# A change to a kernel

A Trainium2 kernel in Tile for eight cores. Each change is traced through the code before it is run; then its result is given, and at the end why.

## The inputs

From the reference program:

~~~python
kernel_name = 'mk_adaln_d1_jaxref_r4_bf691c'
~~~

The reference program's inputs, by name, type and shape, before any split over the cores:

~~~text
L0_attn_x: bfloat16 [8, 1024, 256]
L0_attn_ln_w: bfloat16 [256]
L0_attn_ln_b: bfloat16 [256]
L0_attn_in_proj_w: bfloat16 [256, 1312]
L0_attn_conv_w: bfloat16 [768, 4]
L0_attn_conv_b: bfloat16 [768]
L0_attn_dt_bias: bfloat16 [32]
L0_attn_A_log: bfloat16 [32]
L0_attn_D_skip: bfloat16 [32]
L0_attn_rms_w: bfloat16 [512]
L0_attn_out_proj_w: bfloat16 [512, 256]
L0_attn_mlp_w1: bfloat16 [256, 1024]
L0_attn_mlp_b1: bfloat16 [1024]
L0_attn_mlp_w2: bfloat16 [1024, 256]
L0_attn_mlp_b2: bfloat16 [256]
L0_ffn_w1_w: bfloat16 [1024, 256]
L0_ffn_w1_s: bfloat16 [1024]
L0_ffn_w2_w: bfloat16 [1024, 256]
L0_ffn_w2_s: bfloat16 [1024]
L0_ffn_h1_w: bfloat16 [1024, 1024]
L0_ffn_h1_s: bfloat16 [1024]
L0_ffn_h2_w: bfloat16 [1024, 1024]
L0_ffn_h2_s: bfloat16 [1024]
L0_ffn_w3_w: bfloat16 [256, 1024]
L0_ffn_w3_s: bfloat16 [256]
L0_c: bfloat16 [8, 256]
L0_wmod: bfloat16 [256, 1536]
~~~

## The kernel

This version passes the check below.

~~~python
import numpy as np
import ml_dtypes
from concourse import mybir
BF = mybir.dt.bfloat16
F32 = mybir.dt.float32
ACT = mybir.ActivationFunctionType
OP = mybir.AluOpType
G8 = [list(range(8))]
ALL = ("core_a", "core_b", "hbm")
BLK = (1, 2, 2, 2, 1)
NB = len(BLK)
TI = tuple(sum(BLK[:b]) for b in range(NB))
def input_shard_spec():
    return {
        "L0_attn_x": (ALL, None, None),
        "L0_c": (ALL, None),
        "L0_ffn_w1_w": (ALL, None),
        "L0_ffn_w2_w": (ALL, None),
        "L0_ffn_h1_w": (ALL, None),
        "L0_ffn_h2_w": (ALL, None),
        "L0_ffn_w3_w": (ALL, None),
    }
def _consts():
    k = np.arange(128)
    kk, ii = k[:, None], k[None, :]
    half = (kk // 64) == (ii // 64)
    ident = kk == ii
    tri64 = (kk <= ii) & half
    after = kk > ii
    ones = np.ones((128, 128), bool)
    first = np.broadcast_to(kk < 64, (128, 128))
    after1 = (kk > ii) & (kk < 64)
    ind = np.repeat(kk % 8 == np.arange(8)[None, :], 128, axis=1)
    gm = (kk % 64) <= np.arange(64)[None, :]
    c16 = np.concatenate([np.asarray(a, np.float32) for a in
                          (ident, tri64, after, ones, first, after1, ind, gm)], axis=1)
    s = (k // 8) % 4
    negb = -(s % 2).astype(np.float32)
    mv = (s < 2).astype(np.float32)
    c32 = np.stack([negb, mv, 1 - mv, mv - 1, mv], axis=1).astype(np.float32)
    return c16.astype(ml_dtypes.bfloat16), c32
def kernel(tc, ins, outs):
    nc = tc.nc
    out = outs[0]
    x_d = ins["L0_attn_x"]
    cst = tc.alloc_tile_pool(name="cst", bufs=1)
    wk = tc.alloc_tile_pool(name="wk", bufs=2)
    wk1 = tc.alloc_tile_pool(name="wk1", bufs=1)
    pd = tc.alloc_tile_pool(name="pd", bufs=2, space=_psum())
    pf = tc.alloc_tile_pool(name="pf", bufs=3, space=_psum())
    ps = tc.alloc_tile_pool(name="ps", bufs=3, space=_psum())
    def T(shape, dt, name, tag=None):
        return cst.tile(shape, dt, name=name, tag=tag or name)
    def bc(ap, axis, n):
        a = ap.unsqueeze(axis)
        shp = list(a.shape)
        shp[axis] = n
        return a.to_broadcast(shp)
    xs = T([128, 8, 256], BF, "xs")
    xv = x_d[0].rearrange("(i p) d -> p i d", p=128)
    nc.sync.dma_start(xs[:, 0:1, :], xv[:, 0:1, :])
    crow = T([128, 2], BF, "crow")
    nc.scalar.dma_start(crow[:], ins["L0_c"][:, :].rearrange("o (k p) -> p (o k)", p=128))
    wmod = T([128, 2, 1536], BF, "wmod", "x1")
    wmv = ins["L0_wmod"][:, :].rearrange("(k p) n -> p k n", p=128)
    nc.sync.dma_start(wmod[:, :, 0:512], wmv[:, :, 0:512])
    c16n, c32n = _consts()
    c16_d = nc.inline_tensor(c16n, name="c16_const")
    c32_d = nc.inline_tensor(c32n, name="c32_const")
    c16 = T([128, 1856], BF, "c16")
    c32 = T([128, 5], F32, "c32")
    nc.scalar.dma_start(c16[:, 0:768], c16_d[:, 0:768])
    ident = c16[:, 0:128]
    tri64, after, ones, first, after1 = (c16[:, 128 * j:128 * j + 128] for j in range(1, 6))
    ind = c16[:, 768:1792].rearrange("p (h i) -> p h i", h=8)
    gm = c16[:, 1792:1856]
    R_LW, R_LB, R_CB, R_RMS, R_B1, R_S1, R_S2, R_H1, R_H2 = 0, 2, 4, 10, 14, 22, 30, 38, 46
    nrow = 54
    rows = T([64, 128], BF, "rows")
    def rowload(eng, key, r0, n):
        eng.dma_start(rows[r0:r0 + n, :], ins[key][:].rearrange("(r c) -> r c", c=128))
    def rowb(key, n, name, eng):
        t = T([128, n], BF, name)
        eng.dma_start(t[:], ins[key][:].unsqueeze(0).to_broadcast([128, n]))
        return t
    w_in = T([128, 2, 1312], BF, "w_in")
    w_iv = ins["L0_attn_in_proj_w"][:, :].rearrange("(k p) n -> p k n", p=128)
    nc.sync.dma_start(w_in[:, :, 512:1312], w_iv[:, :, 512:1312])
    rowload(nc.gpsimd, "L0_attn_ln_w", R_LW, 2)
    rowload(nc.gpsimd, "L0_attn_ln_b", R_LB, 2)
    rowload(nc.gpsimd, "L0_attn_conv_b", R_CB, 6)
    dtb = rowb("L0_attn_dt_bias", 32, "dtb", nc.gpsimd)
    alog = rowb("L0_attn_A_log", 32, "alog", nc.gpsimd)
    cwr = T([6, 128, 4], BF, "cwr")
    nc.sync.dma_start(cwr[:], ins["L0_attn_conv_w"][:, :].rearrange("(r c) k -> r c k", c=128))
    nat = T([128, 2, 1024], BF, "nat", "x2")
    nat1 = wk1.tile([128, 2, 256], BF, name="nat1", tag="g2")
    nat3 = wk1.tile([32, 1024], BF, name="nat3", tag="hg")
    nc.sync.dma_start(nat1[:, 0, :], ins["L0_ffn_w1_w"][:, :])
    nc.sync.dma_start(nat1[:, 1, :], ins["L0_ffn_w2_w"][:, :])
    nc.sync.dma_start(nat[:, 0, :], ins["L0_ffn_h1_w"][:, :])
    nc.sync.dma_start(nat[:, 1, :], ins["L0_ffn_h2_w"][:, :])
    nc.sync.dma_start(nat3[:], ins["L0_ffn_w3_w"][:, :])
    nc.sync.dma_start(xs[:, 1:3, :], xv[:, 1:3, :])
    nc.sync.dma_start(c16[:, 768:1856], c16_d[:, 768:1856])
    nc.sync.dma_start(c32[:], c32_d[:, :])
    nc.sync.dma_start(w_in[:, :, 0:512], w_iv[:, :, 0:512])
    dsk = T([4, 8], BF, "dsk")
    nc.sync.dma_start(dsk[:], ins["L0_attn_D_skip"][:].rearrange("(r c) -> r c", c=8))
    rowload(nc.sync, "L0_attn_rms_w", R_RMS, 4)
    for key, r0 in (("L0_attn_mlp_b1", R_B1), ("L0_ffn_w1_s", R_S1),
                    ("L0_ffn_w2_s", R_S2), ("L0_ffn_h1_s", R_H1), ("L0_ffn_h2_s", R_H2)):
        rowload(nc.sync, key, r0, 8)
    nc.sync.dma_start(wmod[:, :, 512:1536], wmv[:, :, 512:1536])
    b2r = rowb("L0_attn_mlp_b2", 256, "b2r", nc.sync)
    s3r = rowb("L0_ffn_w3_s", 256, "s3r", nc.sync)
    wo = T([128, 4, 256], BF, "wo")
    nc.sync.dma_start(wo[:], ins["L0_attn_out_proj_w"][:, :].rearrange("(k p) n -> p k n", p=128))
    m1 = T([128, 2, 1024], BF, "m1")
    nc.sync.dma_start(m1[:], ins["L0_attn_mlp_w1"][:, :].rearrange("(k p) n -> p k n", p=128))
    m2 = T([128, 8, 256], BF, "m2")
    nc.sync.dma_start(m2[:], ins["L0_attn_mlp_w2"][:, :].rearrange("(k p) n -> p k n", p=128))
    nc.sync.dma_start(xs[:, 3:8, :], xv[:, 3:8, :])
    cols = T([128, 64], F32, "cols")
    kcol = T([128, 32], F32, "kcol")
    modb = T([128, 5, 256], BF, "modb")
    gbf = T([128, 256], F32, "gbf")
    gw = T([128, 256], F32, "gw")
    gab2 = T([128, 256], BF, "gab2")
    mcol = T([128, 8], F32, "mcol")
    hres = T([128, 8, 256], BF, "hres")
    xn1 = T([128, 8, 256], BF, "xn1")
    XT = T([128, 2, 1024], BF, "XT")
    dtv = T([128, 8, 32], F32, "dtv")
    dah = T([128, 8, 4, 4, 8], BF, "dah")
    dal = T([128, 8, 4, 4, 8], BF, "dal")
    S = T([128, 512], BF, "S")
    dD = T([128, 4, 128], BF, "dD")
    dC = T([128, 6, 4, 128], BF, "dC")
    Ar = T([128, 32], F32, "Ar")
    cT = T([128, 2], BF, "cT")
    cB = T([128, 2, 128], BF, "cB")
    xpad = []
    for i in range(2):
        t = T([128, 16, 96], BF, f"xpad{i}")
        nc.vector.memset(t[:], 0.0)
        xpad.append(t)
    nh = T([128, 2], F32, "nh")
    nc.vector.memset(nh[:], -0.5)
    def rstd_of(mv, n, name):
        r = wk.tile([128, 2], F32, name=name + "r")
        v = wk.tile([128, 2], F32, name=name + "v")
        nc.gpsimd.tensor_scalar(v[:, 0:n], mv, 1e-5, None, op0=OP.add)
        nc.gpsimd.tensor_tensor(r[:, 0:n], v[:, 0:n], nh[:, 0:n], op=OP.pow)
        return r
    def ln_stats(src, n, name):
        st = wk.tile([128, 2, 6], F32, name=name + "st")
        mv = wk.tile([128, 2, 2], F32, name=name + "mv")
        for i in range(n):
            nc.vector.bn_stats(st[:, i, :], src[:, i, :])
            nc.vector.bn_aggr(mv[:, i, :], st[:, i, :])
        return mv, rstd_of(mv[:, 0:n, 1], n, name)
    def ln_apply(dst, src, n, stats):
        mv, r = stats
        for i in range(n):
            nc.vector.tensor_scalar(dst[:, i, :], src[:, i, :], mv[:, i, 0:1], r[:, i:i + 1],
                                    op0=OP.subtract, op1=OP.mult)
    def layernorm(dst, src, n, name):
        ln_apply(dst, src, n, ln_stats(src, n, name))
    def to_channels(dst, src, n, scale, bias, act=False):
        for k in range(2):
            tp = ps.tile([128, 2, 128], BF, name="tp", tag="sm")
            for i in range(n):
                nc.tensor.transpose(tp[:, i, :], src[:, i, 128 * k:128 * k + 128], ident)
            tv = tp[:, 0:n, :].rearrange("p a b -> p (a b)")
            if act:
                nc.scalar.activation(dst(k), tv, ACT.Identity, scale=scale(k), bias=bias(k))
            else:
                nc.vector.tensor_scalar(dst(k), tv, scale(k), bias(k), op0=OP.mult, op1=OP.add)
    def tap(m, k):
        return kcol[:, 8 + 6 * k + m:9 + 6 * k + m]
    def lnw(k):
        return cols[:, R_LW + k:R_LW + k + 1]
    def lnb(k):
        return cols[:, R_LB + k:R_LB + k + 1]
    def mod_rows(j):
        mp = pf.tile([128, 2, 256], F32, name="mp", tag="ff")
        for kt in range(2):
            nc.tensor.matmul(mp[:].rearrange("p a b -> p (a b)"), lhsT=cB[:, kt, :],
                             rhs=wmod[:, kt, 512 * j:512 * j + 512], start=kt == 0, stop=kt == 1)
        return mp
    def clampgate(dst, src):
        mg = wk.tile([128, 256], F32, name="mg", tag="ot")
        nc.vector.tensor_scalar(mg[:], src, -1.0, 0.25, op0=OP.mult, op1=OP.max)
        nc.vector.tensor_tensor(mg[:], mg[:], src, op=OP.max)
        sg = wk.tile([128, 256], F32, name="sg", tag="ot")
        nc.vector.tensor_scalar(sg[:], src, 0.0, 2.0, op0=OP.is_ge, op1=OP.mult)
        nc.vector.scalar_tensor_tensor(dst, sg[:], -1.0, mg[:], op0=OP.add, op1=OP.mult)
    def prep0():
        nc.scalar.activation(cT[:], crow[:], ACT.Silu)
        nc.vector.tensor_copy(cB[:], bc(cT[:], 2, 128))
        return mod_rows(0)
    def prep1():
        rps = ps.tile([128, 64], BF, name="rps", tag="sm")
        nc.tensor.transpose(rps[:, 0:10], rows[0:10, :], ident[0:10, 0:10])
        nc.vector.tensor_copy(cols[:, 0:10], rps[:, 0:10])
        kps = ps.tile([128, 64], BF, name="kps", tag="sm")
        for k in range(4):
            nc.tensor.transpose(kps[:, 8 + 6 * k:14 + 6 * k], cwr[:, :, k], ident[0:6, 0:6])
        nc.vector.tensor_copy(kcol[:, 8:32], kps[:, 8:32])
    def taps(ms, put):
        for m in ms:
            for k in range(4):
                put(dC[:, m, k, :], ident, tap(m, k))
    def on_act(o, i, sc):
        nc.scalar.activation(o, i, ACT.Copy, scale=sc)
    def on_dve(o, i, sc):
        nc.vector.tensor_scalar(o, i, sc, None, op0=OP.mult)
    def on_pool(o, i, sc):
        nc.gpsimd.tensor_scalar(o, i, sc, None, op0=OP.mult)
    def prep2():
        rps = ps.tile([128, 64], BF, name="rps", tag="sm")
        nc.tensor.transpose(rps[:, 0:nrow], rows[0:nrow, :], ident[0:nrow, 0:nrow])
        nc.vector.tensor_copy(cols[:, 10:nrow], rps[:, 10:nrow])
        dsk16 = T([4, 8, 16], BF, "dsk16")
        nc.vector.tensor_copy(dsk16[:], bc(dsk[:], 2, 16))
        kps = ps.tile([128, 64], BF, name="kps", tag="sm")
        nc.tensor.transpose(kps[:, 0:4], dsk16[:].rearrange("p a b -> p (a b)"), ident[0:4, 0:4])
        nc.vector.tensor_copy(kcol[:, 0:4], kps[:, 0:4])
        for t in range(4):
            on_dve(dD[:, t, :], ident, kcol[:, t:t + 1])
    def prep3():
        mp1, mp2 = mod_rows(1), mod_rows(2)
        yield
        clampgate(modb[:, 2, :], mp1[:, 0, :])
        nc.vector.tensor_copy(modb[:, 3, :], mp1[:, 1, :])
        nc.vector.tensor_scalar(modb[:, 4, :], mp2[:, 0, :], 1.0, None, op0=OP.add)
        nc.gpsimd.tensor_tensor(gab2[:], modb[:, 2, :], b2r[:], op=OP.mult)
        yield
        mps = ps.tile([128, 8], BF, name="mps", tag="sm")
        for k in range(2):
            nc.tensor.transpose(mps[:, 2 * k:2 * k + 1], modb[0:1, 3, 128 * k:128 * k + 128], ident[0:1, 0:1])
            nc.tensor.transpose(mps[:, 4 + 2 * k:5 + 2 * k], modb[0:1, 4, 128 * k:128 * k + 128], ident[0:1, 0:1])
        nc.vector.tensor_copy(mcol[:, 0:8:2], mps[:, 0:8:2])
        clampgate(gbf[:], mp2[:, 1, :])
        nc.gpsimd.tensor_tensor(gw[:], gbf[:], s3r[:], op=OP.mult)
        yield
    mineA = wk1.tile([128, 2, 2, 128], BF, name="mineA", tag="a")
    mineB = T([128, 2, 8, 128], BF, "mineB", "x3")
    mineC = T([128, 8, 32], BF, "mineC")
    gA = T([128, 8, 512], BF, "gA")
    gB1 = T([128, 8, 1024], BF, "gB1")
    gB2 = T([128, 8, 1024], BF, "gB2")
    gC = T([128, 8, 256], BF, "gC")
    def gather(*pairs):
        with tc.collective(replica_groups=G8, shared_outs=[d[:] for d, _ in pairs], sems=len(pairs)) as cc:
            for (dst, src), recv in zip(pairs, cc.sems):
                cc.remote_dma_broadcast_einops(dst[:], src, remote_sem=recv, repeat="R p f -> S p R f")
            for (dst, src), recv in zip(pairs, cc.sems):
                cc.wait_inc(recv, 16, acquire=[dst[:]])
    def weights():
        ta = pf.tile([128, 4, 128], BF, name="ta", tag="ff")
        for w in range(2):
            for k in range(2):
                nc.tensor.transpose(ta[:, 2 * w + k, :], nat1[:, w, 128 * k:128 * k + 128], ident)
        nc.scalar.copy(mineA[:].rearrange("p a b c -> p (a b) c"), ta[:])
        yield
        for w in range(2):
            tb = pf.tile([128, 8, 128], BF, name="tb", tag="ff")
            for k in range(8):
                nc.tensor.transpose(tb[:, k, :], nat[:, w, 128 * k:128 * k + 128], ident)
            nc.scalar.copy(mineB[:, w, :, :], tb[:])
            yield
        tcp = pf.tile([128, 8, 32], BF, name="tcp", tag="ff")
        for k in range(8):
            nc.tensor.transpose(tcp[:, k, :], nat3[:, 128 * k:128 * k + 128], ident[0:32, 0:32])
        nc.scalar.copy(mineC[:], tcp[:])
        gather((gA, mineA[:].rearrange("p a b c -> p (a b c)")),
               (gB1, mineB[:, 0, :, :].rearrange("p b c -> p (b c)")),
               (gB2, mineB[:, 1, :, :].rearrange("p b c -> p (b c)")),
               (gC, mineC[:].rearrange("p b c -> p (b c)")))
    def A1(mt, kt):
        return gA[:, mt, 128 * kt:128 * kt + 128]
    def A2(mt, kt):
        return gA[:, mt, 256 + 128 * kt:256 + 128 * kt + 128]
    w3r = gC[:].rearrange("p r (k o) -> p k r o", k=8)
    EX = [dict() for _ in range(NB)]
    def norms(b):
        n, i0 = BLK[b], TI[b]
        hn = wk.tile([128, 2, 256], BF, name="hn")
        st = ln_stats(xs[:, i0:i0 + n, :], n, "la")
        yield
        ln_apply(hn, xs[:, i0:i0 + n, :], n, st)
        mp = EX[b].pop("mp", None)
        if mp is not None:
            nc.vector.scalar_tensor_tensor(hn[:, 0, :], mp[:, 1, :], 1.0, hn[:, 0, :], op0=OP.add, op1=OP.mult)
            nc.vector.tensor_tensor(hres[:, 0, :], hn[:, 0, :], mp[:, 0, :], op=OP.add)
        else:
            nc.vector.tensor_tensor(hn[:, 0:n], hn[:, 0:n], bc(modb[:, 1, :], 1, n), op=OP.mult)
            nc.vector.tensor_tensor(hres[:, i0:i0 + n, :], hn[:, 0:n], bc(modb[:, 0, :], 1, n), op=OP.add)
        hm = wk.tile([128, 2, 256], BF, name="hm")
        st = ln_stats(hres[:, i0:i0 + n, :], n, "lb")
        yield
        ln_apply(hm, hres[:, i0:i0 + n, :], n, st)
        to_channels(lambda k: XT[:, k, 128 * i0:128 * (i0 + n)], hm, n, lnw, lnb)
        dps = ps.tile([128, 2, 32], F32, name="dps", tag="sm")
        for i in range(n):
            for k in range(2):
                nc.tensor.matmul(dps[:, i, :], lhsT=XT[:, k, 128 * (i0 + i):128 * (i0 + i) + 128],
                                 rhs=w_in[:, k, 1280:1312], start=k == 0, stop=k == 1)
        nc.vector.tensor_tensor(dtv[:, i0:i0 + n, :], dps[:, 0:n], bc(dtb[:], 1, n), op=OP.add)
        yield
    def softplus(i0, i1):
        n = i1 - i0
        nc.scalar.activation(dtv[:, i0:i1, :], dtv[:, i0:i1, :], ACT.Softplus)
        ve = nc.vector
        da = wk1.tile([128, 2, 32], F32, name="da")
        ve.tensor_tensor(da[:, 0:n], dtv[:, i0:i1, :], bc(Ar[:], 1, n), op=OP.mult)
        ve.tensor_scalar(da[:, 0:n], da[:, 0:n], -87.0, None, op0=OP.max)
        for i in range(n):
            dav = bc(da[:, i, :].rearrange("p (r q) -> p r q", q=8), 2, 4)
            ve.tensor_copy(dah[:, i0 + i], dav)
            ve.tensor_tensor(dal[:, i0 + i], dav, dah[:, i0 + i], op=OP.subtract)
    def pre(b):
        n, i0 = BLK[b], TI[b]
        cs = ps.tile([128, 2, 128], F32, name="cs", tag="sm")
        for i in range(n):
            nc.tensor.matmul(cs[:, i, :], lhsT=dah[:, i0 + i].rearrange("p r s q -> p (r s q)"), rhs=tri64,
                             start=True, stop=False)
            nc.tensor.matmul(cs[:, i, :], lhsT=dal[:, i0 + i].rearrange("p r s q -> p (r s q)"), rhs=tri64,
                             start=False, stop=True)
        chi = wk1.tile([128, 2, 128], BF, name="chi")
        nc.vector.tensor_copy(chi[:, 0:n], cs[:, 0:n])
        W = wk1.tile([128, 2, 128], BF, name="W")
        nc.vector.scalar_tensor_tensor(W[:, 0:n], chi[:, 0:n], c32[:, 0:1], cs[:, 0:n], op0=OP.mult, op1=OP.add)
        LT = wk.tile([128, 2, 128], BF, name="LT")
        nc.vector.tensor_scalar(LT[:, 0:n], W[:, 0:n], c32[:, 3:4], c32[:, 4:5], op0=OP.mult, op1=OP.add)
        V = wk1.tile([128, 2, 128], BF, name="V")
        nc.vector.tensor_scalar(V[:, 0:n], W[:, 0:n], c32[:, 1:2], c32[:, 2:3], op0=OP.mult, op1=OP.add)
        Rr = []
        for i in range(n):
            R = wk.tile([128, 8, 128], BF, name="Rr")
            nc.vector.tensor_tensor(R[:], bc(V[:, i, :], 1, 8), ind, op=OP.mult)
            Rr.append(R)
        EX[b].update(LT=LT, Rr=Rr)
    def exps(b):
        n, i0 = BLK[b], TI[b]
        e = EX[b]
        LT = e["LT"]
        cu = ps.tile([128, 2, 5, 32], F32, name="cu", tag="sm")
        for j, lw in enumerate((tri64, after, ones, first, after1)):
            for src, st in ((dah, True), (dal, False)):
                nc.tensor.matmul(cu[:, 0:n, j, :].rearrange("p n (r q) -> p n r q", q=8), lhsT=lw,
                                 rhs=src[:, i0:i0 + n, :, 0, :], start=st, stop=not st)
        ed = wk.tile([128, 2, 5, 32], F32, name="ed")
        nc.scalar.activation(ed[:, 0:n].rearrange("p n a b -> p (n a b)"),
                             cu[:, 0:n].rearrange("p n a b -> p (n a b)"), ACT.Exp)
        e["ed"] = ed
        e["MT"] = [[] for _ in range(n)]
        yield
        for i in range(n):
            for r in range(0, 4, 2):
                MT = wk.tile([128, 16, 64], BF, name="MT", bufs=4)
                df = [pd.tile([128, 512], F32, name=f"df{rr}", tag="diff") for rr in range(2)]
                for rr in range(2):
                    q0 = 32 * (r + rr)
                    for jh in range(2):
                        nc.tensor.matmul(
                            df[rr][64 * jh:64 * jh + 64, :], lhsT=LT[q0:q0 + 32, i, 64 * jh:64 * jh + 64],
                            rhs=e["Rr"][i][q0:q0 + 32, :, 64 * jh:64 * jh + 64],
                            start=True, stop=True, tile_position=(q0, 64 * jh))
                for rr in range(2):
                    nc.scalar.activation(MT[:, 8 * rr:8 * rr + 8, :].rearrange("p h i -> p (h i)"), df[rr][:], ACT.Exp)
                e["MT"][i].append(MT)
                yield
    def clamp(b):
        for i in range(BLK[b]):
            for MT in EX[b]["MT"][i]:
                nc.vector.tensor_scalar(MT[:], MT[:], 1.0, None, op0=OP.min)
    def inproj(b):
        n, i0 = BLK[b], TI[b]
        tb = 128 * n
        xpre = wk.tile([128, 6, 4 + 256], BF, name="xpre")
        if b == 0:
            nc.vector.memset(xpre[:, :, 0:4], 0.0)
        else:
            pt = 128 * BLK[b - 1]
            nc.gpsimd.tensor_copy(xpre[:, :, 0:4], EX[b - 1]["xpre"][:, :, pt:pt + 4])
        EX[b]["xpre"] = xpre
        for m in (4, 0, 2):
            mmp = pf.tile([128, 2, 256], F32, name="mmp", tag="ff")
            for j in range(2):
                for k in range(2):
                    nc.tensor.matmul(mmp[:, j, 0:tb], lhsT=w_in[:, k, 512 + 128 * (m + j):640 + 128 * (m + j)],
                                     rhs=XT[:, k, 128 * i0:128 * i0 + tb], start=k == 0, stop=k == 1)
            nc.scalar.copy(xpre[:, m:m + 2, 4:4 + tb], mmp[:, :, 0:tb])
            yield
    def conv(b):
        n, i0 = BLK[b], TI[b]
        tb = 128 * n
        e = EX[b]
        xpre = e["xpre"]
        xc = wk.tile([128, 6, 256], BF, name="xc")
        zs = wk.tile([128, 4, 256], BF, name="zs")
        e["xc"], e["zs"] = xc, zs
        for m in (4, 0, 2):
            cp = pf.tile([128, 2, 256], F32, name="mmp", tag="ff")
            for j in range(2):
                for k in range(4):
                    nc.tensor.matmul(cp[:, j, 0:tb], lhsT=dC[:, m + j, k, :], rhs=xpre[:, m + j, 1 + k:1 + k + tb],
                                     start=k == 0, stop=k == 3)
            for j in range(2):
                nc.scalar.activation(xc[:, m + j, 0:tb], cp[:, j, 0:tb], ACT.Silu,
                                     bias=cols[:, R_CB + m + j:R_CB + m + j + 1])
            yield
        for m in range(0, 4, 2):
            mmp = pf.tile([128, 2, 256], F32, name="mmp", tag="ff")
            for j in range(2):
                for k in range(2):
                    nc.tensor.matmul(mmp[:, j, 0:tb], lhsT=w_in[:, k, 128 * (m + j):128 + 128 * (m + j)],
                                     rhs=XT[:, k, 128 * i0:128 * i0 + tb], start=k == 0, stop=k == 1)
            nc.scalar.activation(zs[:, m:m + 2, 0:tb], mmp[:, :, 0:tb], ACT.Silu)
            yield
    def scan_a(b, i):
        e = EX[b]
        xc = e["xc"]
        if True:
            c = TI[b] + i
            t0 = 128 * i
            hs = [slice(t0, t0 + 64), slice(t0 + 64, t0 + 128)]
            xp = ps.tile([128, 5, 128], BF, name="xp", tag="sm")
            for t in range(4):
                nc.tensor.transpose(xp[:, t, :], xc[:, t, t0:t0 + 128], ident)
            nc.tensor.transpose(xp[:, 4, :], xc[:, 4, t0:t0 + 128], ident)
            xq = xpad[c % 2]
            xqw = xq[:].rearrange("p h (a e) -> p h a e", a=2)[:, :, :, 0:16]
            nc.vector.tensor_tensor(xqw, xp[:, 0:4, :].rearrange("p t (h a e) -> p (t h) a e", a=2, e=16),
                                    bc(dtv[:, c, :].rearrange("p (h a) -> p h a", a=2), 3, 16), op=OP.mult)
            Bt = wk.tile([128, 128], BF, name="Bt")
            nc.vector.tensor_copy(Bt[:], xp[:, 4, :])
            gp = ps.tile([128, 128], F32, name="gp", tag="sm")
            for jh in range(2):
                nc.tensor.matmul(gp[64 * jh:64 * jh + 64, 0:64], lhsT=xc[:, 4, hs[jh]], rhs=xc[:, 5, hs[jh]],
                                 start=True, stop=True, tile_position=(0, 64 * jh), skip_group_check=True)
            nc.tensor.matmul(gp[0:64, 64:128], lhsT=xc[:, 4, hs[0]], rhs=xc[:, 5, hs[1]],
                             start=True, stop=True, tile_position=(0, 0), skip_group_check=True)
            GT = wk.tile([128, 64], BF, name="GT")
            nc.vector.tensor_tensor(GT[:], gp[:, 0:64], gm, op=OP.mult)
            GO = wk.tile([64, 64], BF, name="GO")
            nc.vector.tensor_copy(GO[:], gp[0:64, 64:128])
            e["ch", i] = dict(xq=xq, xqw=xqw, Bt=Bt, GT=GT, GO=GO)
    def scan_p(b, i):
        e = EX[b]
        ed = e["ed"]
        h = e["ch", i]
        xqw = h["xqw"]
        if True:
            c = TI[b] + i
            def edh(j, p=128):
                return bc(ed[0:p, i, j, :].rearrange("p (h a) -> p h a", a=2), 3, 16)
            S1 = Sd = xd = None
            if c < 7:
                xd = wk.tile([128, 16, 2, 16], BF, name="xd")
                nc.gpsimd.tensor_tensor(xd[:], xqw, edh(1), op=OP.mult)
            xv = wk.tile([64, 16, 2, 16], BF, name="xv")
            nc.gpsimd.tensor_tensor(xv[:], xqw[0:64], edh(4, 64), op=OP.mult)
            if c > 0:
                S1 = wk.tile([128, 512], BF, name="S1")
                nc.gpsimd.tensor_tensor(S1[:].rearrange("p (h e) -> p h e", e=16),
                                        S[:].rearrange("p (h e) -> p h e", e=16), bc(ed[:, i, 3, :], 2, 16), op=OP.mult)
            if 0 < c < 7:
                Sd = wk.tile([128, 32, 16], F32, name="Sd", bufs=1)
                nc.gpsimd.tensor_tensor(Sd[:], S[:].rearrange("p (h e) -> p h e", e=16),
                                        bc(ed[:, i, 2, :], 2, 16), op=OP.mult)
            h.update(S1=S1, Sd=Sd, xd=xd, xv=xv)
    def scan_m(b, i):
        GT = EX[b]["ch", i]["GT"]
        for MT in EX[b]["MT"][i]:
            nc.vector.tensor_tensor(MT[:], MT[:], bc(GT[:], 1, 16), op=OP.mult)
    def scan_b(b, i):
        e = EX[b]
        xc, ed = e["xc"], e["ed"]
        h = e["ch", i]
        S1, Sd, xd, xv, Bt, GO = h["S1"], h["Sd"], h["xd"], h["xv"], h["Bt"], h["GO"]
        if True:
            c = TI[b] + i
            t0 = 128 * i
            hs = [slice(t0, t0 + 64), slice(t0 + 64, t0 + 128)]
            yop = ps.tile([128, 512], F32, name="yop", tag="sm")
            lo_p = 0 if c > 0 else 64
            if c > 0:
                nc.tensor.matmul(yop[0:64, :], lhsT=xc[:, 5, hs[0]], rhs=S[:], start=True, stop=True,
                                 tile_position=(0, 0))
                nc.tensor.matmul(yop[64:128, :], lhsT=xc[:, 5, hs[1]], rhs=S1[:], start=True, stop=False,
                                 tile_position=(0, 64))
            nc.tensor.matmul(yop[64:128, :], lhsT=GO[:], rhs=xv[:].rearrange("p h a e -> p (h a e)"),
                             start=c == 0, stop=True, tile_position=(0, 64))
            yo = wk.tile([128, 32, 16], BF, name="yo")
            if c == 0:
                nc.gpsimd.memset(yo[0:64], 0.0)
            nc.vector.tensor_tensor(yo[lo_p:128], yop[lo_p:128].rearrange("p (h e) -> p h e", e=16),
                                    bc(ed[lo_p:128, i, 0, :], 2, 16), op=OP.mult)
            if c < 7:
                sp = ps.tile([128, 512], F32, name="sp", tag="sm")
                nc.tensor.matmul(sp[:], lhsT=Bt[:], rhs=xd[:].rearrange("p h a e -> p (h a e)"), start=True, stop=True)
                if c == 0:
                    nc.vector.tensor_copy(S[:], sp[:])
                else:
                    nc.vector.tensor_tensor(S[:], Sd[:].rearrange("p h e -> p (h e)"), sp[:], op=OP.add)
            h["yo"] = yo
    def gated_a(b, i):
        e = EX[b]
        xc, zs = e["xc"], e["zs"]
        if True:
            t0 = 128 * i
            h = e["ch", i]
            xq, MTs, yo = h["xq"], e["MT"][i], h["yo"]
            yps = [ps.tile([128, 4, 64], F32, name=f"yp{jh}", tag="sm") for jh in range(2)]
            for t in range(4):
                for par in range(2):
                    for s in range(4):
                        pr = 4 * t + s
                        hd = 2 * pr + par
                        for jh in range(2):
                            q0 = 64 * jh
                            nc.tensor.matmul(yps[jh][32 * s:32 * s + 32, t, :],
                                             lhsT=xq[q0:q0 + 64, pr, 32 * par:32 * par + 32],
                                             rhs=MTs[hd // 16][q0:q0 + 64, hd % 16, :],
                                             start=(t == 0 and par == 0), stop=False,
                                             skip_group_check=True, tile_position=(q0, 32 * s))
            yg = wk.tile([128, 4, 128], BF, name="yg")
            for jh in range(2):
                sl = slice(t0 + 64 * jh, t0 + 64 * jh + 64)
                for t in range(4):
                    nc.tensor.matmul(yps[jh][:, t, :], lhsT=dD[:, t, :], rhs=xc[:, t, sl], start=False,
                                     stop=False, skip_group_check=True)
                for t in range(4):
                    nc.tensor.matmul(yps[jh][:, t, :], lhsT=yo[:, 8 * t:8 * t + 8, :].rearrange("p h e -> p (h e)"),
                                     rhs=ident[:, 64 * jh:64 * jh + 64], start=False, stop=t == 3,
                                     skip_group_check=True)
                nc.vector.tensor_tensor(yg[:, :, 64 * jh:64 * jh + 64], yps[jh][:], zs[:, :, sl], op=OP.mult)
            y2 = wk.tile([128, 4, 128], BF, name="y2")
            nc.gpsimd.tensor_tensor(y2[:], yg[:], yg[:], op=OP.mult)
            h["yg"], h["y2"] = yg, y2
    def gated_b(b, i):
        e = EX[b]
        h = e["ch", i]
        yg, y2 = h["yg"], h["y2"]
        if i == 0:
            e["o2"] = wk.tile([128, 2, 256], BF, name="o2")
        o2 = e["o2"]
        if True:
            c = TI[b] + i
            op_ = ps.tile([128, 257], F32, name="op_", tag="sm")
            for t in range(4):
                nc.tensor.matmul(op_[:, 0:256], lhsT=yg[:, t, :], rhs=wo[:, t, :], start=t == 0, stop=t == 3)
            for t in range(4):
                nc.tensor.matmul(op_[:, 256:257], lhsT=y2[:, t, :], rhs=ones[:, 0:1], start=t == 0, stop=t == 3)
            ms = wk.tile([128, 1], F32, name="ms")
            nc.vector.tensor_scalar(ms[:], op_[:, 256:257], 1.0 / 512, None, op0=OP.mult)
            rs = rstd_of(ms[:], 1, "rs")
            nc.vector.scalar_tensor_tensor(o2[:, i, :], op_[:, 0:256], rs[:, 0:1], hres[:, c, :],
                                           op0=OP.mult, op1=OP.add)
    def norm2(b):
        n, i0 = BLK[b], TI[b]
        e = EX[b]
        h2 = wk.tile([128, 2, 256], BF, name="h2", tag="hn")
        layernorm(h2, e["o2"], n, "lc")
        e["h2"] = h2
    def tr2(b):
        n = BLK[b]
        i0 = TI[b]
        h2T = wk.tile([128, 2, 256], BF, name="h2T")
        to_channels(lambda k: h2T[:, k, 0:128 * n], EX[b]["h2"], n, lnw, lnb, act=b == 0)
        EX[b]["h2T"] = h2T
    def mlp1(b):
        tb = 128 * BLK[b]
        e = EX[b]
        h2T = e["h2T"]
        a = wk1.tile([128, 8, 256], BF, name="a")
        e["a"] = a
        for m in range(0, 8, 2):
            mmp = pf.tile([128, 2, 256], F32, name="mmp", tag="ff")
            for j in range(2):
                for k in range(2):
                    nc.tensor.matmul(mmp[:, j, 0:tb], lhsT=m1[:, k, 128 * (m + j):128 + 128 * (m + j)],
                                     rhs=h2T[:, k, 0:tb], start=k == 0, stop=k == 1)
            for j in range(2):
                nc.scalar.activation(a[:, m + j, 0:tb], mmp[:, j, 0:tb], ACT.Relu,
                                     bias=cols[:, R_B1 + m + j:R_B1 + m + j + 1])
            yield
    def mlp2(b):
        n, i0 = BLK[b], TI[b]
        e = EX[b]
        o2, a = e["o2"], e["a"]
        xb = wk.tile([128, 2, 256], BF, name="xb")
        nc.gpsimd.tensor_tensor(xb[:, 0:n], xs[:, i0:i0 + n, :], bc(gab2[:], 1, n), op=OP.add)
        for i in range(n):
            c = i0 + i
            mo = pf.tile([128, 256], F32, name="mo", tag="ff")
            for k in range(8):
                nc.tensor.matmul(mo[:], lhsT=a[:, k, 128 * i:128 * i + 128], rhs=m2[:, k, :],
                                 start=k == 0, stop=k == 7)
            at = wk.tile([128, 256], BF, name="at")
            nc.vector.tensor_tensor(at[:], mo[:], o2[:, i, :], op=OP.add)
            nc.vector.tensor_tensor(at[:], at[:], modb[:, 2, :], op=OP.mult)
            nc.vector.tensor_tensor(xn1[:, c, :], at[:], xb[:, i, :], op=OP.add)
            yield
        h3 = wk.tile([128, 2, 256], BF, name="h3", tag="hm")
        layernorm(h3, xn1[:, i0:i0 + n, :], n, "ld")
        e["h3"] = h3
    def tr3(b):
        n = BLK[b]
        h3T = wk.tile([128, 2, 256], BF, name="h3T")
        to_channels(lambda k: h3T[:, k, 0:128 * n], EX[b]["h3"], n, lambda k: mcol[:, 4 + 2 * k:5 + 2 * k],
                    lambda k: mcol[:, 2 * k:2 * k + 1])
        EX[b]["h3T"] = h3T
    def ffn1(b):
        tb = 128 * BLK[b]
        h3T = EX[b]["h3T"]
        hg = wk1.tile([128, 8, 256], BF, name="hg")
        EX[b]["hg"] = hg
        for m in range(8):
            uv = pf.tile([128, 2, 256], F32, name="mmp", tag="ff")
            for k in range(2):
                nc.tensor.matmul(uv[:, 0, 0:tb], lhsT=A1(m, k), rhs=h3T[:, k, 0:tb], start=k == 0, stop=k == 1)
            for k in range(2):
                nc.tensor.matmul(uv[:, 1, 0:tb], lhsT=A2(m, k), rhs=h3T[:, k, 0:tb], start=k == 0, stop=k == 1)
            su = wk.tile([128, 256], BF, name="su")
            nc.scalar.activation(su[:, 0:tb], uv[:, 0, 0:tb], ACT.Silu, scale=cols[:, R_S1 + m:R_S1 + m + 1])
            nc.vector.scalar_tensor_tensor(hg[:, m, 0:tb], uv[:, 1, 0:tb], cols[:, R_S2 + m:R_S2 + m + 1],
                                           su[:, 0:tb], op0=OP.mult, op1=OP.mult)
            if m % 2:
                yield
    hold, held = [], []
    def ffnh(b, src, w, R_, name):
        tb = 128 * BLK[b]
        src = EX[b][src]
        dst = (T([128, 8, 256], BF, name, "x1") if name == "g1" else
               wk1.tile([128, 8, 256], BF, name=name))
        EX[b][name] = dst
        for m in range(0, 8, 2):
            hp = pf.tile([128, 2, 256], F32, name="mmp", tag="ff")
            for j in range(2):
                for k in range(8):
                    nc.tensor.matmul(hp[:, j, 0:tb], lhsT=w[:, m + j, 128 * k:128 * k + 128], rhs=src[:, k, 0:tb],
                                     start=k == 0, stop=k == 7)
            def gelus(m=m, hp=hp):
                for j in range(2):
                    nc.scalar.activation(dst[:, m + j, 0:tb], hp[:, j, 0:tb], ACT.Gelu,
                                         scale=cols[:, R_ + m + j:R_ + m + j + 1])
            if hold:
                held.append(gelus)
            else:
                gelus()
            yield
    def ffn3(b):
        n, i0 = BLK[b], TI[b]
        g2 = EX[b]["g2"]
        ov = out[:, :, :].rearrange("r (i p) d -> p r i d", p=128)
        ogs = []
        for i in range(n):
            c = i0 + i
            wp = pf.tile([128, 256], F32, name="mo", tag="ff")
            for k in range(8):
                nc.tensor.matmul(wp[:], lhsT=g2[:, k, 128 * i:128 * i + 128], rhs=w3r[:, k], start=k == 0, stop=k == 7)
            ot = wk.tile([128, 256], F32, name="ot")
            nc.vector.tensor_tensor(ot[:], wp[:], gw[:], op=OP.mult)
            of = wk.tile([128, 256], BF, name="of")
            nc.vector.tensor_tensor(of[:], ot[:], xn1[:, c, :], op=OP.add)
            ogs.append((T([128, 8, 256], BF, f"og{c}", "x2" if c % 2 == 0 else "x3"), of[:]))
            if i < n - 1:
                yield
        gather(*ogs)
        for i, (og, _) in enumerate(ogs):
            nc.sync.dma_start(ov[:, :, i0 + i, :], og[:])
        yield
    def run(g):
        for _ in g:
            pass
    def chain(*gs):
        for g in gs:
            yield from g
    def take(g, k):
        for _ in range(k):
            if next(g, g) is g:
                return
    def mixer(b, nn, fh=iter(()), ex=None):
        n = BLK[b]
        scan_a(b, 0)
        scan_p(b, 0)
        yield
        if n > 1:
            scan_a(b, 1)
            yield
        scan_m(b, 0)
        scan_b(b, 0)
        if n > 1:
            scan_p(b, 1)
        yield
        gated_a(b, 0)
        take(nn, 1)
        yield
        if n > 1:
            scan_m(b, 1)
            scan_b(b, 1)
        gated_b(b, 0)
        yield
        if n > 1:
            gated_a(b, 1)
            take(nn, 1)
            yield
        if ex is not None:
            hold.append(1)
            take(ex, 2)
            take(fh, 1)
        if n > 1:
            gated_b(b, 1)
        norm2(b)
        if ex is not None:
            for _ in range(2):
                take(ex, 1)
                take(fh, 1)
            run(ex)
            hold.pop()
            for g in held:
                g()
            held.clear()
        else:
            yield
            yield
        tr2(b)
        yield
        run(mlp1(b))
        run(nn)
        yield
        run(mlp2(b))
    def interleave(*gs):
        gs = list(gs)
        while gs:
            for g in list(gs):
                if next(g, g) is g:
                    gs.remove(g)
                else:
                    yield
    def prologue():
        n0, n1, n2, w, p3 = norms(0), norms(1), norms(2), weights(), prep3()
        m = mixer(0, iter(()))
        take(n0, 1)
        EX[0]["mp"] = mp = prep0()
        take(n0, 1)
        prep1()
        taps((4, 5), on_dve)
        nc.scalar.activation(Ar[:], alog[:], ACT.Exp)
        taps((0, 1), on_act)
        take(w, 1)
        run(n0)
        nc.vector.tensor_scalar(Ar[:], Ar[:], -1.0, None, op0=OP.mult)
        taps((2, 3), on_pool)
        softplus(0, 1)
        run(inproj(0))
        pre(0)
        run(w)
        nc.vector.tensor_scalar(modb[:, 1, :], mp[:, 1, :], 1.0, None, op0=OP.add)
        nc.vector.tensor_copy(modb[:, 0, :], mp[:, 0, :])
        run(conv(0))
        take(n1, 1)
        e0 = exps(0)
        take(e0, 1)
        take(n1, 1)
        take(m, 1)
        run(e0)
        clamp(0)
        prep2()
        take(m, 1)
        for t in range(4):
            on_pool(wo[:, t, :], wo[:, t, :], cols[:, R_RMS + t:R_RMS + t + 1])
        take(m, 1)
        run(n1)
        take(m, 1)
        take(p3, 1)
        take(m, 1)
        softplus(1, 3)
        take(m, 3)
        take(p3, 1)
        pre(1)
        run(m)
        e1, ip = exps(1), inproj(1)
        take(e1, 2)
        take(ip, 1)
        take(p3, 1)
        take(n2, 1)
        for _ in e1:
            take(ip, 1)
        run(ip)
        take(n2, 1)
        EX[2]["nn"] = n2
    Eng = mybir.EngineType
    with tc.manual_schedule(engines={Eng.Activation, Eng.PE, Eng.DVE, Eng.Pool}):
        prologue()
        for b in range(NB):
            f3 = ffn3(b - 1) if b > 0 else iter(())
            last = b + 1 == NB
            f1 = ffn1(b)
            fh = chain(ffnh(b, "hg", gB1, R_H1, "g1"), ffnh(b, "g1", gB2, R_H2, "g2"))
            if 0 < b and b + 2 < NB:
                softplus(TI[b + 2], TI[b + 2] + BLK[b + 2])
            if not last and b > 0:
                for _ in inproj(b + 1):
                    take(f3, 1)
            run(f3)
            cv = conv(b + 1) if not last else iter(())
            take(cv, 2)
            tr3(b)
            if last:
                run(f1)
                run(fh)
                break
            ex = exps(b + 2) if b + 2 < NB else None
            m = mixer(b + 1, norms(b + 3) if b + 3 < NB else iter(()), fh, ex)
            take(f1, 1)
            take(cv, 1)
            if b > 0 and ex is not None:
                pre(b + 2)
            take(f1, 1)
            take(m, 1)
            take(cv, 1)
            take(f1, 1)
            if BLK[b + 1] > 1:
                take(m, 1)
            run(cv)
            clamp(b + 1)
            if b == 0:
                run(EX[2]["nn"])
            run(f1)
            if b == 0:
                softplus(TI[2], TI[3])
                take(m, 1)
                take(fh, 1)
                take(m, 1)
                pre(2)
                take(fh, 1)
            for _ in m:
                take(fh, 1)
            run(fh)
        run(ffn3(NB - 1))
    for p in (ps, pf, pd, wk1, wk, cst):
        p.release()
def _psum():
    import concourse.bass as bass
    return bass.MemoryType.PSUM
~~~

## The check

Each version is built for the chip and then run in the instruction-level simulator with its race detector on. The run must end, and the outputs must be finite and agree with the reference within bounds. A version can fail by a data race, a semaphore race, a deadlock, NaN or inf, wrong values, a read of memory that it has not written, or a refusal by the build. The simulator fills memory that was never written with NaN and refuses most reads of bytes that still belong to an earlier tile. Tile gives a tile its slot at its first write; tiles of one tag take their slots in the order in which the code first writes them, while other ready work may be reordered; a deadlock over slots is found when the kernel is built.

## Change 1, to the kernel above

~~~diff
--- before.py
+++ after.py
@@ -191,11 +191,12 @@
         return mp
     def clampgate(dst, src):
         mg = wk.tile([128, 256], F32, name="mg", tag="ot")
-        nc.vector.tensor_scalar(mg[:], src, -1.0, 0.25, op0=OP.mult, op1=OP.max)
-        nc.vector.tensor_tensor(mg[:], mg[:], src, op=OP.max)
+        nc.gpsimd.tensor_scalar(mg[:], src, 0.25, -0.25, op0=OP.max, op1=OP.add)
         sg = wk.tile([128, 256], F32, name="sg", tag="ot")
-        nc.vector.tensor_scalar(sg[:], src, 0.0, 2.0, op0=OP.is_ge, op1=OP.mult)
-        nc.vector.scalar_tensor_tensor(dst, sg[:], -1.0, mg[:], op0=OP.add, op1=OP.mult)
+        nc.gpsimd.tensor_scalar(sg[:], src, -0.25, None, op0=OP.min)
+        nc.gpsimd.tensor_tensor(mg[:], mg[:], sg[:], op=OP.add)
+        nc.gpsimd.tensor_scalar(sg[:], src, 0.0, 0.5, op0=OP.is_ge, op1=OP.mult)
+        nc.gpsimd.tensor_tensor(dst, mg[:], sg[:], op=OP.add)
     def prep0():
         nc.scalar.activation(cT[:], crow[:], ACT.Silu)
         nc.vector.tensor_copy(cB[:], bc(cT[:], 2, 128))
@@ -221,28 +222,32 @@
     def prep2():
         rps = ps.tile([128, 64], BF, name="rps", tag="sm")
         nc.tensor.transpose(rps[:, 0:nrow], rows[0:nrow, :], ident[0:nrow, 0:nrow])
-        nc.vector.tensor_copy(cols[:, 10:nrow], rps[:, 10:nrow])
+        nc.scalar.copy(cols[:, 10:nrow], rps[:, 10:nrow])
         dsk16 = T([4, 8, 16], BF, "dsk16")
-        nc.vector.tensor_copy(dsk16[:], bc(dsk[:], 2, 16))
+        nc.gpsimd.tensor_copy(dsk16[:], bc(dsk[:], 2, 16))
         kps = ps.tile([128, 64], BF, name="kps", tag="sm")
         nc.tensor.transpose(kps[:, 0:4], dsk16[:].rearrange("p a b -> p (a b)"), ident[0:4, 0:4])
-        nc.vector.tensor_copy(kcol[:, 0:4], kps[:, 0:4])
+        nc.scalar.copy(kcol[:, 0:4], kps[:, 0:4])
         for t in range(4):
-            on_dve(dD[:, t, :], ident, kcol[:, t:t + 1])
+            on_act(dD[:, t, :], ident, kcol[:, t:t + 1])
     def prep3():
         mp1, mp2 = mod_rows(1), mod_rows(2)
-        yield
-        clampgate(modb[:, 2, :], mp1[:, 0, :])
-        nc.vector.tensor_copy(modb[:, 3, :], mp1[:, 1, :])
-        nc.vector.tensor_scalar(modb[:, 4, :], mp2[:, 0, :], 1.0, None, op0=OP.add)
+        nc.scalar.copy(gw[:], mp1[:, 0, :])
+        nc.scalar.copy(modb[:, 3, :], mp1[:, 1, :])
+        nc.scalar.copy(modb[:, 4, :], mp2[:, 0, :])
+        nc.scalar.copy(gbf[:], mp2[:, 1, :])
+        yield
+        clampgate(modb[:, 2, :], gw[:])
         nc.gpsimd.tensor_tensor(gab2[:], modb[:, 2, :], b2r[:], op=OP.mult)
         yield
         mps = ps.tile([128, 8], BF, name="mps", tag="sm")
         for k in range(2):
             nc.tensor.transpose(mps[:, 2 * k:2 * k + 1], modb[0:1, 3, 128 * k:128 * k + 128], ident[0:1, 0:1])
             nc.tensor.transpose(mps[:, 4 + 2 * k:5 + 2 * k], modb[0:1, 4, 128 * k:128 * k + 128], ident[0:1, 0:1])
-        nc.vector.tensor_copy(mcol[:, 0:8:2], mps[:, 0:8:2])
-        clampgate(gbf[:], mp2[:, 1, :])
+        nc.vector.tensor_copy(mcol[:, 0:4:2], mps[:, 0:4:2])
+        nc.vector.tensor_scalar(mcol[:, 4:8:2], mps[:, 4:8:2], 1.0, None, op0=OP.add)
+        yield
+        clampgate(gbf[:], gbf[:])
         nc.gpsimd.tensor_tensor(gw[:], gbf[:], s3r[:], op=OP.mult)
         yield
     mineA = wk1.tile([128, 2, 2, 128], BF, name="mineA", tag="a")
@@ -302,7 +307,11 @@
         st = ln_stats(hres[:, i0:i0 + n, :], n, "lb")
         yield
         ln_apply(hm, hres[:, i0:i0 + n, :], n, st)
+        if b == 1:
+            yield
         to_channels(lambda k: XT[:, k, 128 * i0:128 * (i0 + n)], hm, n, lnw, lnb)
+        if b == 1:
+            yield
         dps = ps.tile([128, 2, 32], F32, name="dps", tag="sm")
         for i in range(n):
             for k in range(2):
@@ -693,7 +702,8 @@
         if n > 1:
             scan_a(b, 1)
             yield
-        scan_m(b, 0)
+        if b > 0:
+            scan_m(b, 0)
         scan_b(b, 0)
         if n > 1:
             scan_p(b, 1)
@@ -718,14 +728,14 @@
             gated_b(b, 1)
         norm2(b)
         if ex is not None:
-            for _ in range(2):
-                take(ex, 1)
-                take(fh, 1)
+            take(ex, 1)
+            take(fh, 1)
             run(ex)
             hold.pop()
             for g in held:
                 g()
             held.clear()
+            take(fh, 1)
         else:
             yield
             yield
@@ -770,42 +780,76 @@
         take(n1, 1)
         take(m, 1)
         run(e0)
+        take(n1, 1)
         clamp(0)
+        take(n1, 1)
         prep2()
-        take(m, 1)
+        scan_m(0, 0)
+        take(n1, 1)
         for t in range(4):
             on_pool(wo[:, t, :], wo[:, t, :], cols[:, R_RMS + t:R_RMS + t + 1])
         take(m, 1)
-        run(n1)
+        take(p3, 1)
+        softplus(1, 1 + BLK[1])
+        take(m, 1)
+        pre(1)
         take(m, 1)
         take(p3, 1)
+        e1, ip = exps(1), inproj(1)
+        take(e1, 1)
+        take(ip, 1)
+        take(e1, 1)
         take(m, 1)
-        softplus(1, 3)
-        take(m, 3)
+        take(ip, 1)
+        take(e1, 1)
         take(p3, 1)
-        pre(1)
+        take(ip, 1)
+        take(e1, 1)
+        take(m, 2)
+        run(e1)
+        cv = conv(1)
+        take(cv, 1)
+        take(m, 1)
+        take(cv, 1)
         run(m)
-        e1, ip = exps(1), inproj(1)
-        take(e1, 2)
-        take(ip, 1)
         take(p3, 1)
+        take(cv, 1)
+        f1 = ffn1(0)
+        fh = chain(ffnh(0, "hg", gB1, R_H1, "g1"), ffnh(0, "g1", gB2, R_H2, "g2"))
+        m1 = mixer(1, norms(3), fh, exps(2))
+        take(m1, 1)
+        tr3(0)
+        take(cv, 1)
+        clamp(1)
+        take(m1, 1)
+        run(cv)
+        take(f1, 1)
+        take(m1, 1)
         take(n2, 1)
-        for _ in e1:
-            take(ip, 1)
-        run(ip)
+        take(f1, 2)
         take(n2, 1)
-        EX[2]["nn"] = n2
+        take(m1, 1)
+        run(n2)
+        run(f1)
+        softplus(TI[2], TI[3])
+        take(m1, 1)
+        take(fh, 1)
+        pre(2)
+        take(fh, 1)
+        for _ in m1:
+            take(fh, 1)
+        run(fh)
     Eng = mybir.EngineType
     with tc.manual_schedule(engines={Eng.Activation, Eng.PE, Eng.DVE, Eng.Pool}):
         prologue()
-        for b in range(NB):
-            f3 = ffn3(b - 1) if b > 0 else iter(())
+        for b in range(1, NB):
+            f3 = ffn3(b - 1)
             last = b + 1 == NB
             f1 = ffn1(b)
             fh = chain(ffnh(b, "hg", gB1, R_H1, "g1"), ffnh(b, "g1", gB2, R_H2, "g2"))
-            if 0 < b and b + 2 < NB:
+            if b + 2 < NB:
                 softplus(TI[b + 2], TI[b + 2] + BLK[b + 2])
-            if not last and b > 0:
+            if not last:
                 for _ in inproj(b + 1):
                     take(f3, 1)
             run(f3)
@@ -820,7 +864,7 @@
             m = mixer(b + 1, norms(b + 3) if b + 3 < NB else iter(()), fh, ex)
             take(f1, 1)
             take(cv, 1)
-            if b > 0 and ex is not None:
+            if ex is not None:
                 pre(b + 2)
             take(f1, 1)
             take(m, 1)
@@ -830,16 +874,7 @@
                 take(m, 1)
             run(cv)
             clamp(b + 1)
-            if b == 0:
-                run(EX[2]["nn"])
             run(f1)
-            if b == 0:
-                softplus(TI[2], TI[3])
-                take(m, 1)
-                take(fh, 1)
-                take(m, 1)
-                pre(2)
-                take(fh, 1)
             for _ in m:
                 take(fh, 1)
             run(fh)
~~~

### Trace

1. Hunks in diff order.
- `clampgate`: five Pool ops replace four DVE ops; tiles `mg`, `sg` (tag `ot`, two slots).
- `prep2`: the copies to `cols` and `kcol` and the `dD` scaling go to Activation, `dsk16` to Pool.
- `prep3`: `mp1`, `mp2` (tag `ff`) are copied at once to `gw`, `modb[:, 3]`, `modb[:, 4]`, `gbf`; the +1 moves to `mcol`; four yields instead of three.
- `norms`: two extra yields for b == 1.
- `mixer`: `scan_m(b, 0)` is skipped for b = 0; under `hold` there are two `fh` takes instead of three, with one more after the release.
- `prologue`: re-sequenced; it now also runs block 0's `tr3`/`ffn1`/`ffnh` and mixer(1), through local names `cv`, `f1`, `fh`, `m1`.
- Main loop: starts at b = 1; the b == 0 branches go.

2. `clampgate` arithmetic. The old form is sign(x)·max(|x|, 0.25). The new form is max(x, .25) − .25 + min(x, −.25) + .5·(x ≥ 0). At x = 1: .75 − .25 + .5 = 1. At .1: 0 − .25 + .5 = .25. At −.1: 0 − .25 + 0 = −.25. At −1: 0 − 1 + 0 = −1. The values agree.
Does Pool touch PSUM? The Trainium skill's PSUM page says GpSimd cannot access it. The sources are now `gw[:]` and `gbf[:]`, F32 tiles in SBUF, filled by `nc.scalar.copy(gw[:], mp1[:, 0, :])` and its sibling. In `clampgate(gbf[:], gbf[:])` only the last op writes dst, after every read of src. This hunk is sound.

3. `prep3` columns. Transposes land in `mps` columns 0, 2 (shift) and 4, 6 (scale). `mcol[:, 0:4:2]` takes 0, 2; `mcol[:, 4:8:2]` takes 4, 6 plus 1. `tr3` reads `mcol[:, 4 + 2 * k...]` and `mcol[:, 2 * k...]`, which match. `modb[:, 4]` has no other reader. `gw` first holds the raw gate, is read in p3 take 2, and is overwritten in take 4 by `gbf * s3r`. There are four `take(p3, 1)` calls, so all four parts run. `gab2` comes in take 2, before `mlp2(0)`; `mcol` in take 3, before `tr3(0)`.

4. `prep2`. `dsk` and `dsk16` are SBUF, legal for Pool. PSUM reads by Activation into SBUF are legal. `on_act` takes a [128, 1] scale from `kcol`, as the taps do. `wo` scaling follows `prep2`, so `cols[R_RMS...]` exist.

5. `norms(1)`: five parts. The takes are one after `conv(0)`, one before `take(m, 1)`, one after `run(e0)`, one after `clamp(0)`, one after `scan_m(0, 0)`: five. `dtv` of tiles 1–2 is written before `softplus(1, 1 + BLK[1])`.
For mixer(0), `scan_m(0, 0)` stands after `clamp(0)` and after `scan_a(0, 0)` (take 1 gives `GT`), and ahead of `gated_a` (take 3). Right order.

6. mixer(0) has nine parts. Takes: 1 before `run(e0)`; scan_b; gated_a; gated_b; norm2; two more (empty part, `tr2`); mlp1; then `run(m)` for mlp2. `exps(1)`: five parts, four takes and `run(e1)`. `inproj(1)`: three takes, three parts. `conv(1)`: three takes come before `take(m1, 1)`, so `xc` 4–5, 0–1, 2–3 are written before `scan_a(1, 0)`; `run(cv)` gives all `zs` before `gated_a(1, 0)`.
Slots: `MT` has four; block 1's third and fourth tiles reuse block 0's, whose last reader `gated_a(0, 0)` was issued earlier. `Rr` has two; the second of `pre(1)` reuses block 0's, read out in `exps(0)`. No wait points forward.

7. Does local `m1` hide the weight tile `m1`? `m1 = mixer(...)` is local to `prologue`; `mlp1` closes over the name in `kernel`. No effect.

8. mixer(1), n = 2, `ex` = exps(2). Its parts: #1 scan_a/scan_p 0; #2 scan_a 1; #3 scan_m/scan_b 0, scan_p 1; #4 gated_a 0; #5 scan_m/scan_b 1, gated_b 0; #6 gated_a 1; #7 starts with `hold.append(1)`.
`take(m1, 1)` occurs after its creation (#1), after `clamp(1)` (#2), after the first `take(f1, 1)` (#3), after the second `take(n2, 1)` (#4), after `softplus(TI[2], TI[3])` (#5). `pre(2)` comes before #7, so `LT` and `Rr` for exps(2) exist.

9. How many `fh` parts have run when `hold` starts? `fh` is `chain(ffnh(..."hg"..."g1"), ffnh(..."g1"..."g2"))`, four parts each, m = 0, 2, 4, 6. Before the loop: `take(fh, 1)`, `pre(2)`, `take(fh, 1)`: parts 1 and 2 (g1 m = 0, 2). `for _ in m1`: #6, then part 3 (g1 m = 4). Then #7 is entered with only three parts done.
In #7: `take(ex, 2)`, `take(fh, 1)` is part 4: g1 m = 6. `if hold: held.append(gelus)`, so the writes of `g1[:, 6]` and `g1[:, 7]` are postponed.
Then `gated_b`, `norm2`, `take(ex, 1)` and `take(fh, 1)`: part 5. The first generator ends and the second starts with `src = EX[b]["g1"]`, m = 0. Its matmuls have `rhs=src[:, k, 0:tb]` for k = 0..7, tb = 128. Columns k = 6 and 7 are read here, while their `gelus` sits in `held`. It runs only later, at `for g in held: g()`, after `run(ex)`.

10. Was this so before? Old b = 0: two m takes, then m #3, fh 1, m #4, fh 2; loop #5, fh 3; #6, fh 4; #7 held parts 5, 6, 7. All four g1 parts had written directly, and only g2 outputs were held, read later. The same count holds in the unchanged loop for b ≥ 1: #1 and #2 first, then #3–#6 give fh 1–4. The new prologue takes #5 before the first fh part, so one part is missing.

11. Can ordering repair it? Dependencies follow the order in which the code emits accesses, and PE is under `manual_schedule`. The read precedes the write, so the later gelu becomes a write after a read. There is no cycle: the gelu of part 4 waits for PE, and PE does not wait for it. With two held `hp` tiles, the three `ff` slots are not exhausted either.
What do the bytes hold? `g1` has tag `x1`, one slot, shared with `wmod` of [128, 2, 1536] BF, 6144 bytes per partition. `g1[:, 6, :]` starts at 6·512 = 3072 and `g1[:, 7]` ends at 4096, inside `wmod`'s bytes. This is the first `g1`, block 0, so no earlier `g1` wrote there. The bytes still belong to `wmod`.

12. Remaining places: `hg` is complete at `run(f1)` before fh part 1; `g2(0)` is finished by `run(fh)` before `ffn3(0)`; `norms(3)` gets its takes in #4 and #6, the rest inside mixer(1). Nothing else is found.

13. Weighing: the early read of `g1[:, 6:8]` happens on every schedule, since program order itself puts the read first. No earlier fault was found. The forecast is a read of bytes that `g1` has not written and that still hold `wmod`.

Verdict before the run: it reads memory that it has not written, or goes out of bounds (chance of passing: 4 in 100).

### Result

The version read memory that it had not written, or went out of bounds.

~~~text
concourse.bass_interp.WorkerFailure: Worker process crashed during simulation: 1 (exit code 1), 2 (exit code 1), 3 (exit code 1), 4 (exit code 1), 5 (exit code 1), 6 (exit code 1), 7 (exit code 1), 8 (exit code 1)
Worker 1 raised RuntimeError: Attempt to read data for sbuf tensor g1_1190 (id: 180) accessed memory that's potentially conflicting with
- wmod_116 (line 53, id: 8)
(The other workers' errors are in this exception's `raised`, and on stderr.)
~~~

## Trying a fix

Step 9 already found this fault. The message's `g1_1190` is block 0's `g1`, whose columns 6 and 7 still wait in `held`, and `wmod_116` is the earlier tile of tag `x1`. One repair is to run four `fh` parts before `hold`; one more take after `pre(2)` restores the old count.

~~~diff
--- before.py
+++ after.py
@@ -836,5 +836,5 @@
         take(fh, 1)
         pre(2)
-        take(fh, 1)
+        take(fh, 2)
         for _ in m1:
             take(fh, 1)
~~~

Three `fh` parts now precede the loop over `m1` and the fourth follows mixer part 6, so every `g1` column is written before `hold`. Under `hold`, only parts 5 and 6 are postponed: two `hp` tiles in three `ff` slots, and nothing reads `g2` before the release. Slots of `MT`, `Rr`, `ed` and `xpad` recount cleanly. The remaining risk is a fault later in the run that the early stop hid. Chance of passing: 91 in 100.

The patched version passed the check.

The patch cures the fault: with `take(fh, 2)`, all of `g1` is written in program order before any part reads it, and the run passes. It undoes no hunk; part 3 of `fh` moves ahead of mixer part 6, part 4 moves ahead of `hold.append(1)`, and the later parts each move up by one take. By the code, an extra take right after `run(f1)` would serve too, since `hg` is complete there (not run). The patched version was not run on a chip, and no hunk was tested alone.

## Why change 1 failed

Rule: dependencies follow the order in which the code emits the accesses, so a read emitted before its write is ordered before it, and the late write only waits for the read.

Before the change, what protected these lines was the count alone: four `fh` parts ran before `hold.append(1)`, so only `g2` outputs were postponed, and `ffn3` reads those after the release.

A chip's output would be wrong too: by the code, PE reads old `wmod` bytes, and `g2[:, 0]` and `g2[:, 1]` come out wrong (not run).

The trace in hindsight. Steps 9 and 11 decided it and hold.

Step 10 is false in "The same count holds in the unchanged loop for b ≥ 1: #1 and #2 first". It holds for b = 1 and 2 only. At b = 3, `BLK[4]` is 1, so `if BLK[b + 1] > 1:` skips the second take, and `ex` is `None`, so nothing is held. The cause does not rest on this. The trace named no second fault, and the patched version showed none.

To carry over. When a change re-sequences generators that defer writes through a list such as `held`, count the parts run before deferral starts and check that no part taken before the flush reads a deferred output.
